# A change to a kernel

A Trainium2 kernel in Tile for eight cores. Each change is traced through the code before it is run; then its result is given, and at the end why.

## The inputs

From the reference program:

~~~python
kernel_name = 'mk_prb_d2_jaxref_r8_1bbb47'
~~~

The reference program's inputs, by name, type and shape, before any split over the cores:

~~~text
L0_attn_x: bfloat16 [2, 1024, 256]
L0_attn_Wq: bfloat16 [256, 256]
L0_attn_bq: bfloat16 [256]
L0_attn_Wk: bfloat16 [256, 64]
L0_attn_bk: bfloat16 [64]
L0_attn_Wv: bfloat16 [256, 64]
L0_attn_bv: bfloat16 [64]
L0_attn_Wo: bfloat16 [256, 256]
L0_attn_bo: bfloat16 [256]
L0_ffn_w_gating: bfloat16 [2, 256, 1024]
L0_ffn_w_linear: bfloat16 [1024, 256]
L1_attn_wq: bfloat16 [256, 256]
L1_attn_wk: bfloat16 [256, 256]
L1_attn_wv: bfloat16 [256, 256]
L1_attn_wo: bfloat16 [256, 256]
L1_attn_inv_freq: bfloat16 [8]
L1_ffn_w_gate_up: bfloat16 [2048, 256]
L1_ffn_w_proj: bfloat16 [256, 1024]
~~~

## The kernel

This version passes the check below. Parts that the changes do not touch are left out, as marked.

~~~python
import math
import ml_dtypes
import numpy as np
import concourse.bass as bass
from concourse import mybir
BF = mybir.dt.bfloat16
F32 = mybir.dt.float32
I32 = mybir.dt.int32
I16 = mybir.dt.int16
ALU = mybir.AluOpType
ACTF = mybir.ActivationFunctionType
AX = mybir.AxisListType
ALLC = ("core_a", "core_b", "hbm")
SHIFTROW = -56.0
BIG = 2.0 ** 100
NPAIR = 9
def input_shard_spec():
    return {
        "L0_attn_x": ("core_a", None, None),
        "L0_ffn_w_gating": (None, None, ALLC),
        "L0_ffn_w_linear": (ALLC, None),
        "L1_ffn_w_gate_up": (ALLC, None),
        "L1_ffn_w_proj": (None, ALLC),
        "L1_attn_wq": (ALLC, None),
        "L1_attn_wk": (ALLC, None),
        "L1_attn_wv": (ALLC, None),
        "L1_attn_wo": (ALLC, None),
    }
def _pair_block(j, i):
    return j - i if i <= j else i - j - 1
# ... lines 31 to 46 left out
def kernel(tc, ins, outs):
# ... lines 48 to 55 left out
    slot = np.arange(128) % 8
    onehot = (slot[None, :] == np.arange(8)[:, None]).astype(np.float32)
    msk = np.zeros((128, 706), np.float32)
    for j in range(4):
        msk[32 * j:32 * j + 8, 0:128] = onehot
        msk[32 * j:32 * j + 8, 128:640] = np.tile(-BIG * (1.0 - onehot), (1, 4))
# ... lines 62 to 66 left out
    wo_scr = nc.dram_tensor("wo_scr", [256, 256], BF)
    qkv_scr = [nc.dram_tensor("qkv_scr%d" % w, [256, 256], BF) for w in range(3)]
# ... lines 69 to 72 left out
    def ind(pj, i):
        return (pj * (-1) + (i + 7)) >> 3
    def block(pj, i):
        if i == 0:
            return pj
        if i >= 4:
            return pj * (-1) + (i - 1)
        t = ind(pj, i)
        return (pj + (-i)) + t * (pj * (-2) + (2 * i - 1))
    from contextlib import ExitStack
    with ExitStack() as es:
        sb = es.enter_context(tc.tile_pool(name="sb", bufs=1))
        wk_pool = es.enter_context(tc.tile_pool(name="wk", bufs=2))
        pP = es.enter_context(tc.tile_pool(name="pP", bufs=14))
        ps = es.enter_context(tc.tile_pool(name="ps", bufs=1, space=bass.MemoryType.PSUM))
        ET = mybir.EngineType
        es.enter_context(tc.manual_schedule(engines={ET.PE, ET.Activation, ET.DVE, ET.Pool}))
        def st_tile(shape, dt=F32, name="st"):
            return ps.tile(shape, dt, tag="st", bufs=3, name=name)
        def mm_tile(shape, dt=F32, name="mm"):
            return ps.tile(shape, dt, tag="mm", bufs=1, name=name)
        V = nc.vector
        S = nc.scalar
        G = nc.gpsimd
        PE = nc.tensor
        xs = sb.tile([128, NPAIR, 256], BF, name="xs")
        xin = ins["L0_attn_x"]
        def load_x(eng, pj, i):
            b = block(pj, i)
            if not isinstance(b, int):
                b = b.with_bounds(min_val=0, max_val=7)
            eng.dma_start(out=xs[:, i, :], in_=xin[0, bass.ds(b * 128, 128), :])
        tab = sb.tile([128, NPAIR, 18], F32, name="tab")
        cstt = sb.tile([128, 256], BF, name="cstt")
        wkv = sb.tile([128, 2, 128], BF, name="wkv")
        wq = sb.tile([128, 2, 256], BF, name="wq")
        brow = sb.tile([128, 640], BF, name="brow")
        wo = sb.tile([128, 2, 256], BF, name="wo")
        raw0 = sb.tile([128, 768], BF, name="raw0")
        raw1 = sb.tile([128, 768], BF, name="raw1")
        raw2 = sb.tile([128, 256], BF, name="raw2")
        epst = sb.tile([128, 1], F32, name="epst")
        V.memset(epst[:], 1e-5)
        dum = sb.tile([128, 4], F32, name="dum")
        S.activation(dum[:, 0:1], epst[:], ACTF.Sqrt)
        mhalf = sb.tile([128, 4], F32, name="mhalf")
        kpad = sb.tile([128, NPAIR, 8, 32], BF, name="kpad")
        S.memzero(brow[:])
        S.memzero(kpad[:, 1:8].rearrange("p a b d -> p (a b d)"))
        WQE = nc.gpsimd
# ... lines 123 to 141 left out
        G.dma_start(out=raw0[:, 512:768], in_=ins["L0_ffn_w_linear"][:, :])
# ... lines 143 to 150 left out
        mskt = sb.tile([128, 706], BF, name="mskt")
        nc.sync.dma_start(out=mskt[:], in_=msk_d[:, :])
        ident = cstt[:, 0:128]
        tri = cstt[:, 128:256]
        ones = sb.tile([128, 128], BF, name="ones")
        V.memset(ones[:], 0.0)
        V.memset(ones[0:1, :], 1.0)
        zrow = sb.tile([1, 128], BF, name="zrow")
        V.memset(zrow[:], 0.0)
        onec = sb.tile([128, 1], BF, name="onec")
        V.memset(onec[:], 1.0)
        qpad = sb.tile([128, 2, 8, 4, 32], BF, name="qpad")
# ... lines 163 to 168 left out
        mv = sb.tile([128, NPAIR, 2], F32, name="mv")
        rstd = sb.tile([128, NPAIR], F32, name="rstd")
        nmr = sb.tile([128, NPAIR], F32, name="nmr")
        xn = sb.tile([128, NPAIR, 256], BF, name="xn")
        xnT = sb.tile([128, NPAIR, 2, 128], BF, name="xnT")
        qT = sb.tile([128, 2, 2, 4, 128], BF, name="qT")
        kT = sb.tile([128, NPAIR, 2, 128], BF, name="kT")
        vab = sb.tile([128, NPAIR, 8, 18], BF, name="vab")
        qsel = sb.tile([128, 3, 2, 4, 128], BF, name="qsel")
        mA = tab[:, :, 16:17]
        mB = tab[:, :, 17:18]
        def stats(t):
            st6 = wk_pool.tile([128, 6], F32, tag="st6", bufs=4, name="st6")
            V.bn_stats(st6[:], xs[:, t, :])
            V.bn_aggr(mv[:, t, :], st6[:])
        def pool_rsqrt(dst, var, n, add):
            a = wk_pool.tile([128, n], F32, tag="nwa", name="nwa")
            G.tensor_scalar(out=a[:], in0=var, scalar1=1.0, scalar2=add, op0=ALU.mult, op1=ALU.add)
            G.tensor_tensor(out=dst, in0=a[:], in1=mhalf[:, 0:n], op=ALU.pow)
        def xnorm(eng, t, dst=None):
            eng.tensor_scalar(out=xn[:, t, :] if dst is None else dst, in0=xs[:, t, :], scalar1=mv[:, t, 0:1], scalar2=rstd[:, t:t + 1], op0=ALU.subtract, op1=ALU.mult)
        def swap_rope(src, tabs, dst, shape, tagp):
            t1 = wk_pool.tile([128] + shape, F32, tag=tagp + "1", name="t1")
            t2 = wk_pool.tile([128] + shape, F32, tag=tagp + "2", name="t2")
            V.tensor_tensor(out=t1[:], in0=src, in1=tabs(0, 8, 1), op=ALU.mult)
            ix = (slice(None),) * len(shape)
            for e in range(2):
                V.tensor_tensor(out=t2[ix + (slice(e, None, 2),)], in0=src[ix + (slice(1 - e, None, 2),)], in1=tabs(8 + e, 16, 2), op=ALU.mult)
            V.tensor_tensor(out=dst, in0=t1[:], in1=t2[:], op=ALU.add)
        def kv_mm(pk, a, t):
            for kc in range(2):
                PE.matmul(pk[:, a, 0:128], lhsT=xnT[:, t, kc, :], rhs=wkv[:, kc, :], start=(kc == 0), stop=False)
            PE.matmul(pk[:, a, 0:128], lhsT=ones[:], rhs=brow[:, 0:128], start=False, stop=True)
        def sl(t0, T, step):
            return slice(t0, t0 + (T - 1) * step + 1, step)
        def k_side(pk, t0, T, step):
            ts = sl(t0, T, step)
            kv = pk[:, 0:T, 0:64].rearrange("p t (h d) -> p t h d", d=8)
            swap_rope(kv, lambda a, b, st: tab[:, ts, a:b:st].unsqueeze(2).to_broadcast([128, T, 8, (b - a + st - 1) // st]), kpad[:, ts, :, 0:8], [T, 8, 8], "rk%d" % T)
        def v_side(pk, t0, T, step, halves):
            ts = sl(t0, T, step)
            vv = pk[:, 0:T, 64:128].rearrange("p t (h d) -> p t h d", d=8)
            if "A" in halves:
                V.tensor_tensor(out=vab[:, ts, :, 0:8], in0=vv, in1=mA[:, ts].unsqueeze(2).to_broadcast([128, T, 8, 8]), op=ALU.mult)
            if "B" in halves:
                V.tensor_tensor(out=vab[:, ts, :, 9:17], in0=vv, in1=mB[:, ts].unsqueeze(2).to_broadcast([128, T, 8, 8]), op=ALU.mult)
        def k_tr(ptk, a, t):
            for s in range(2):
                PE.transpose(ptk[:, a, s, :], kpad[:, t, 4 * s:4 * s + 4, :].rearrange("p j d -> p (j d)"), ident)
        pay0 = sb.tile([128, 768], BF, name="pay0")
        pay1 = sb.tile([128, 1024], BF, name="pay1")
        gat0 = sb.tile([128, 8, 768], BF, name="gat0")
        gat1 = sb.tile([128, 8, 1024], BF, name="gat1")
        def weights0_a():
            e = sb.tile([128, 768], BF, name="w8e")
            V.tensor_scalar(out=e[:].bitcast(I16), in0=raw0[:].bitcast(I16), scalar1=0x7F80, scalar2=None, op0=ALU.bitwise_and)
            V.tensor_scalar(out=e[:], in0=e[:], scalar1=float(2.0 ** -6), scalar2=1.5 * 2.0 ** 4, op0=ALU.max, op1=ALU.mult)
            w0[0] = e
        def weights0_b():
            e = w0[0]
            t = sb.tile([128, 768], BF, name="w8t")
            G.tensor_tensor(out=t[:], in0=raw0[:], in1=e[:], op=ALU.add)
            rs67()
            G.tensor_tensor(out=pay0[:], in0=t[:], in1=e[:], op=ALU.subtract)
            G.tensor_scalar(out=pay0[:, 512:768], in0=pay0[:, 512:768], scalar1=0.5, scalar2=1.0, op0=ALU.mult, op1=ALU.mult)
        own = (0, 8)
        for t in own:
            stats(t)
            S.activation(rstd[:, t:t + 1], mv[:, t, 1:2], ACTF.Sqrt, bias=epst[:])
        pt2 = mm_tile([128, 2, 2, 128], BF, name="pt2")
        for a, t in enumerate(own):
            V.reciprocal(rstd[:, t:t + 1], rstd[:, t:t + 1])
            xnorm(V, t)
            for c in range(2):
                PE.transpose(pt2[:, a, c, :], xn[:, t, c * 128:(c + 1) * 128], ident)
        V.tensor_copy(out=xnT[:, 0], in_=pt2[:, 0])
        S.copy(out=xnT[:, 8], in_=pt2[:, 1])
# ... lines 246 to 251 left out
        G.tensor_copy(out=vab[:, :, :, 8], in_=mA.to_broadcast([128, NPAIR, 8]))
        G.tensor_copy(out=vab[:, :, :, 17], in_=mB.to_broadcast([128, NPAIR, 8]))
        ffi = []
        xf = wk_pool.tile([128, 2, 256], F32, tag="xf", bufs=1, name="xf")
        for c, t in enumerate(own):
            xnorm(G, t, xf[:, c])
        wqp = wq[:].rearrange("p c (s j g d) -> p c s g j d", s=2, j=4, g=4)
        bqp = brow[:, 128:384].rearrange("p (s j g d) -> p s g j d", s=2, j=4, g=4)
        pa = [st_tile([128, 2, 512], F32, name="pa%d" % c) for c in range(2)]
        def q_mm(c):
            for s in range(2):
                o = pa[c][:, 1, 128 * s:128 * s + 128].rearrange("p (g j d) -> p g j d", g=4, j=4)
                for kc in range(2):
                    PE.matmul(o, lhsT=xnT[:, own[c], kc, :], rhs=wqp[:, kc, s], start=(kc == 0), stop=False)
                PE.matmul(o, lhsT=ones[:], rhs=bqp[:, s], start=False, stop=True)
        def kv_own(c):
            for kc in range(2):
                PE.matmul(pa[c][:, 0, 0:128], lhsT=xnT[:, own[c], kc, :], rhs=wkv[:, kc, :], start=(kc == 0), stop=False)
            PE.matmul(pa[c][:, 0, 0:128], lhsT=ones[:], rhs=brow[:, 0:128], start=False, stop=True)
        def q_rope(c, s0, n):
            swap_rope(pa[c][:, 1, 128 * s0:128 * s0 + 128 * n].rearrange("p (x d) -> p x d", d=8), lambda a, b, st: tab[:, own[c], a:b:st].unsqueeze(1).to_broadcast([128, 16 * n, (b - a + st - 1) // st]),
                      qpad[:, c, 4 * s0:4 * s0 + 4 * n, :, 0:8].rearrange("p x j d -> p (x j) d"), [16 * n, 8], "rq%d" % n)
        def k_own(c):
            kv = pa[c][:, 0, 0:64].rearrange("p (h d) -> p h d", d=8)
            swap_rope(kv, lambda x, y, st: tab[:, own[c], x:y:st].unsqueeze(1).to_broadcast([128, 8, (y - x + st - 1) // st]), kpad[:, own[c], :, 0:8], [8, 8], "rko")
        def v_own(c):
            V.tensor_tensor(out=vab[:, own[c], :, 9 * c:9 * c + 8], in0=pa[c][:, 0, 64:128].rearrange("p (h d) -> p h d", d=8), in1=(mB if c else mA)[:, own[c]].unsqueeze(1).to_broadcast([128, 8, 8]), op=ALU.mult)
        def q_tr(ptq, c, s0, n):
            for x in range(4 * s0, 4 * s0 + 4 * n):
                PE.transpose(ptq[:, x, :], qpad[:, c, x].rearrange("p j d -> p (j d)"), ident)
        w0 = {}
        kv_own(0)
# ... lines 284 to 287 left out
        ptk0 = ps.tile([128, 2, 128], BF, tag="acc", name="ptk0")
        k_tr(ptk0[:].unsqueeze(1), 0, 0)
        q_rope(0, 0, 1)
        ptq0 = mm_tile([128, 8, 128], BF, name="ptq0")
        q_tr(ptq0, 0, 0, 1)
        S.copy(out=kT[:, 0], in_=ptk0[:])
# ... lines 294 to 296 left out
        def own8a():
            q_tr(ptq0, 0, 1, 1)
            k_own(1)
            ptk8 = ps.tile([128, 2, 128], BF, tag="acc", name="ptk8")
            k_tr(ptk8[:].unsqueeze(1), 0, 8)
            q_rope(1, 0, 2)
            v_own(1)
            V.tensor_copy(out=qT[:, 0, 1], in_=ptq0[:, 4:8])
            V.tensor_copy(out=kT[:, 8], in_=ptk8[:])
            weights0_a()
            stats(6)
            stats(7)
        def own8b():
            ptq1 = mm_tile([128, 8, 128], BF, name="ptq1")
            q_tr(ptq1, 1, 0, 2)
            V.tensor_copy(out=qT[:, 1].rearrange("p s g n -> p (s g) n"), in_=ptq1[:])
        def rs67():
            pool_rsqrt(rstd[:, 6:8], mv[:, 6:8, 1], 2, 1e-5)
        def xn67():
            for t in (6, 7):
                xnorm(V, t)
        def q_select():
            for i in (1, 2, 3):
                ci = ind(pid_v, i).with_bounds(min_val=0, max_val=1)
                V.tensor_copy(out=qsel[:, i - 1].rearrange("p s g n -> p (s g n)"), in_=qT[:, bass.ds(ci, 1)].rearrange("p c s g n -> p (c s g n)"))
        oN = sb.tile([128, 2, 256], BF, name="oN")
        oT = sb.tile([128, 2, 256], BF, name="oT")
        last_pair = 3
        accs = {}
        def s_exp(m, s, i):
            sps = [st_tile([128, 2, 512], name="sp") for _ in range(2)]
            for j in range(4):
                if i == 0:
                    q_op = qT[32 * j:32 * j + 9, 0, s]
                elif i >= 4:
                    q_op = qT[32 * j:32 * j + 9, 1, s]
                else:
                    q_op = qsel[32 * j:32 * j + 9, i - 1, s]
                PE.matmul(sps[j // 2][:, j % 2, :], lhsT=kT[32 * j:32 * j + 9, i, s, :], rhs=q_op.rearrange("p g n -> p (g n)"), start=True, stop=True)
            Ps = []
            for jj in range(2):
                P = pP.tile([128, 2, 4, 128], BF, tag="P", name="P")
# ... lines 339 to 341 left out
        def mask(P, eng):
            eng.tensor_tensor(out=P[:].rearrange("p a g n -> p (a g) n"), in0=P[:].rearrange("p a g n -> p (a g) n"), in1=tri.unsqueeze(1).to_broadcast([128, 8, 128]), op=ALU.mult)
        def acc_init(s):
            accs[s] = ps.tile([128, 16, 18], F32, tag="acc", name="acc%d" % s)
            PE.matmul(accs[s][:].rearrange("p a b -> p (a b)"), lhsT=zrow[:], rhs=brow[0:1, 0:288], start=True, stop=False, skip_group_check=True)
        def pv(s, i, jj, P):
            lo, hi = (0, 9) if i == 0 else ((9, 18) if i >= 4 else (0, 18))
            for a in range(2):
                j = jj * 2 + a
                for g in range(4):
                    PE.matmul(accs[s][:, j * 4 + g, lo:hi], lhsT=P[:, a, g, :], rhs=vab[:, i, s * 4 + j, lo:hi], start=False, stop=(i == last_pair), skip_group_check=True)
        yo = [sb.tile([128, 256 + 4 * c], BF, name="yo%d" % c) for c in range(2)]
        def in_range(rec, n, k):
            t = wk_pool.tile([128, 32], F32, tag="okt", name="okt")
            V.tensor_scalar(out=t[:, 0:n], in0=rec, scalar1=1e-30, scalar2=None, op0=ALU.is_ge)
            V.scalar_tensor_tensor(out=t[:, 0:n], in0=rec, scalar=1e30, in1=t[:, 0:n], op0=ALU.is_le, op1=ALU.mult)
            V.tensor_reduce(out=yo[1][:, 256 + k:257 + k], in_=t[:, 0:n], axis=AX.X, op=ALU.min)
        recs = {}
        def attn_out(s):
            av = accs[s][:].rearrange("p h (c e) -> p h c e", c=2)
            rec = wk_pool.tile([128, 16, 2], F32, tag="rec", name="rec")
            recs[s] = rec
            V.reciprocal(rec[:], av[:, :, :, 8])
            for c in range(2):
                V.tensor_tensor(out=oN[:, c, 128 * s:128 * s + 128].rearrange("p (h d) -> p h d", d=8), in0=av[:, :, c, 0:8], in1=rec[:, :, c:c + 1].to_broadcast([128, 16, 8]), op=ALU.mult)
        def attn_tr(s, tile_fn):
            pto = tile_fn([128, 2, 128], BF, name="pto")
            for c in range(2):
                PE.transpose(pto[:, c, :], oN[:, c, 128 * s:128 * s + 128], ident)
            V.tensor_copy(out=oT[:, s, :], in_=pto[:].rearrange("p c n -> p (c n)"))
        ob = {}
        def o_tile(t0, shape, dt, name):
            if t0 == 4:
                return ps.tile(shape, dt, tag="acc", name=name)
            return mm_tile(shape, dt, name=name)
        def others_tr(t0, T):
            p = o_tile(t0, [128, T, 2, 128], BF, "pt2b")
            for a in range(T):
                for c in range(2):
                    PE.transpose(p[:, a, c, :], xn[:, t0 + a, c * 128:(c + 1) * 128], ident)
            ob[t0] = p
        def others_ev(t0, T):
            V.tensor_copy(out=xnT[:, t0:t0 + T], in_=ob[t0][:])
        def others_mm(t0, T):
            pk = o_tile(t0, [128, T, 128], F32, "pk")
            ob[t0] = pk
            for a in range(T):
                kv_mm(pk, a, t0 + a)
        def others_rope(t0, T):
            k_side(ob[t0], t0, T, 1)
            v_side(ob[t0], t0, T, 1, "AB" if t0 < 4 else "B")
        def others_kt(t0, T):
            ptk = o_tile(t0, [128, T, 2, 128], BF, "ptk")
            for a in range(T):
                k_tr(ptk, a, t0 + a)
            ob[t0] = ptk
        def others_ke(t0, T):
            V.tensor_copy(out=kT[:, t0:t0 + T], in_=ob[t0][:])
        def rs123():
            pool_rsqrt(rstd[:, 1:4], mv[:, 1:4, 1], 3, 1e-5)
        def others_xn():
            for t in (1, 2, 3):
                xnorm(V, t)
        hold = []
        def weights1():
            w3 = raw1[:].rearrange("p (g n) -> p g n", n=64)
            sc = sb.tile([128, 12], F32, name="sc")
            V.tensor_reduce(out=sc[:], in_=w3, axis=AX.X, op=ALU.add, apply_absolute_value=True)
            scb = sb.tile([128, 12], BF, name="scb")
            V.tensor_scalar(out=scb[:], in0=sc[:], scalar1=1.0 / 64.0, scalar2=1e-8, op0=ALU.mult, op1=ALU.max)
            hold.append(scb)
            rsc = sb.tile([128, 12], F32, name="rsc")
            V.reciprocal(rsc[:], scb[:])
            hold.append(rsc)
        def weights1_w():
            w3 = raw1[:].rearrange("p (g n) -> p g n", n=64)
            rsc = hold.pop()
            wn = sb.tile([128, 12, 64], F32, name="wn")
            G.tensor_tensor(out=wn[:], in0=w3, in1=rsc[:].unsqueeze(2).to_broadcast([128, 12, 64]), op=ALU.mult)
            hold.append(wn)
        def weights1_b():
            wn = hold[1]
            wa = sb.tile([128, 12, 64], BF, name="wa")
            wb = sb.tile([128, 12, 64], BF, name="wb")
            V.tensor_scalar(out=wa[:], in0=wn[:], scalar1=0.501953125, scalar2=None, op0=ALU.is_gt)
            V.tensor_scalar(out=wb[:], in0=wn[:], scalar1=-0.501953125, scalar2=None, op0=ALU.is_lt)
            G.tensor_tensor(out=wa[:], in0=wa[:], in1=wb[:], op=ALU.subtract)
            hold.append(wa)
        def weights1_c():
            what = sb.tile([128, 12, 64], BF, name="what")
            G.tensor_tensor(out=what[:], in0=hold[2][:], in1=hold[0][:].unsqueeze(2).to_broadcast([128, 12, 64]), op=ALU.mult)
            hold.append(what)
        def weights1_t():
            whf = hold[3][:].rearrange("p g n -> p (g n)")
            pt = mm_tile([128, 8, 128], BF, name="pt")
            for hb in range(2):
                for kc in range(2):
                    PE.transpose(pt[:, hb * 2 + kc, :], whf[:, hb * 256 + kc * 128:hb * 256 + kc * 128 + 128], ident)
            for dc in range(2):
                PE.transpose(pt[:, 4 + dc, :], whf[:, 512 + dc * 128:512 + dc * 128 + 128], ident)
            for kc in range(2):
                PE.transpose(pt[:, 6 + kc, :], raw2[:, kc * 128:kc * 128 + 128], ident)
            V.tensor_copy(out=pay1[:], in_=pt[:].rearrange("p a b -> p (a b)"))
        def gather0():
            with tc.collective(replica_groups=[list(range(8))], shared_outs=[gat0[:]], sems=1) as cc:
                (ra,) = cc.sems
                ia = cc.remote_dma_broadcast_einops(gat0[:], pay0[:], remote_sem=ra, repeat="R p f -> S p R f")
                cc.wait_inc(ra, ia, acquire=[gat0[:]])
        def gather1():
            with tc.collective(replica_groups=[list(range(8))], shared_outs=[gat1[:]], sems=1) as cc:
                (rb,) = cc.sems
                ib = cc.remote_dma_broadcast_einops(gat1[:], pay1[:], remote_sem=rb, repeat="R p f -> S p R f")
                cc.wait_inc(rb, ib, acquire=[gat1[:]])
# ... lines 455 to 459 left out
        wat2 = [sb.tile([128, 2, 256], BF, name="wat2_%d" % w) for w in range(3)]
        woT = sb.tile([128, 8, 256], BF, name="woT")
        def l1_weights():
            for w in (1, 0, 2):
                G.tensor_copy(out=wat2[w][:].rearrange("p k (r n) -> p r k n", r=8), in_=wat[:, :, :, w, :])
            for kc in range(2):
                nc.sync.dma_start(out=wo_scr[128 * kc:128 * kc + 128, :].rearrange("p (r n) -> p r n", r=8), in_=wat[:, :, kc, 3, :])
            for j in range(4):
                nc.sync.dma_start(out=woT[32 * j:32 * j + 32], in_=wo_scr[:, :].rearrange("(h p) o -> p h o", p=32))
        xq = sb.tile([128, 2, 256], BF, name="xq")
        xqT = sb.tile([128, 2, 256], BF, name="xqT")
        actq = sb.tile([128, 8, 256], BF, name="actq")
        def ffn0_in_e():
            e = wk_pool.tile([128, 2, 256], F32, tag="xe", bufs=1, name="xe")
            V.tensor_scalar(out=e[:].bitcast(I32), in0=xf[:].bitcast(I32), scalar1=0x7F800000, scalar2=None, op0=ALU.bitwise_and)
            V.tensor_scalar(out=e[:], in0=e[:], scalar1=2.0 ** -6, scalar2=1.5 * 2.0 ** 20, op0=ALU.max, op1=ALU.mult)
            ffi.append(e)
        def ffn0_in_g():
            e = ffi[0]
            G.tensor_tensor(out=xf[:], in0=xf[:], in1=e[:], op=ALU.add)
            G.tensor_tensor(out=xq[:], in0=xf[:], in1=e[:], op=ALU.subtract)
        def ffn0_in_t():
            ptx = mm_tile([128, 2, 2, 128], BF, name="ptx")
            for c in range(2):
                for kc in range(2):
                    PE.transpose(ptx[:, kc, c, :], xq[:, c, kc * 128:(kc + 1) * 128], ident)
            V.tensor_copy(out=xqT[:], in_=ptx[:].rearrange("p k c n -> p k (c n)"))
        gu0 = {}
        def ffn0_mm(h2, gu):
            pg = mm_tile([128, 2, 256], F32, name="pg")
            for a in range(2):
                hb = h2 * 2 + a
                for kc in range(2):
                    PE.matmul(pg[:, a, :], lhsT=wg[:, hb, gu, kc, :], rhs=xqT[:, kc, :], start=(kc == 0), stop=(kc == 1))
            dst = wk_pool.tile([128, 2, 256], BF, tag="gu%d" % gu, bufs=3 - gu, name="gu")
            gu0[(h2, gu)] = dst
            V.tensor_copy(out=dst[:], in_=pg[:])
        def ffn0_tanh(h2):
            gb = gu0[(h2, 0)]
            w1 = wk_pool.tile([128, 2, 256], BF, tag="w1", name="w1")
            G.tensor_tensor(out=w1[:], in0=gb[:], in1=gb[:], op=ALU.mult)
            G.tensor_scalar(out=w1[:], in0=w1[:], scalar1=0.044715, scalar2=1.0, op0=ALU.mult, op1=ALU.add)
            G.tensor_tensor(out=w1[:], in0=w1[:], in1=gb[:], op=ALU.mult)
            gu0[(h2, 3)] = w1
        def ffn0_tanh2(h2):
            th = wk_pool.tile([128, 2, 256], F32, tag="th", name="th")
            S.activation(th[:], gu0[(h2, 3)][:], ACTF.Tanh, scale=math.sqrt(2.0 / math.pi))
            gu0[(h2, 2)] = th
        def ffn0_act(h2):
            gb, ub, th = (gu0[(h2, x)] for x in range(3))
            g2 = wk_pool.tile([128, 2, 256], BF, tag="g2", name="g2")
            V.scalar_tensor_tensor(out=g2[:], in0=th[:], scalar=1.0, in1=gb[:], op0=ALU.add, op1=ALU.mult)
            V.tensor_tensor(out=g2[:], in0=g2[:], in1=ub[:], op=ALU.mult)
            e = wk_pool.tile([128, 512], BF, tag="a8e", name="e")
            gf = g2[:].rearrange("p a n -> p (a n)")
            V.tensor_scalar(out=e[:].bitcast(I16), in0=gf.bitcast(I16), scalar1=0x7F80, scalar2=None, op0=ALU.bitwise_and)
            V.tensor_scalar(out=e[:], in0=e[:], scalar1=2.0 ** -5, scalar2=1.5 * 2.0 ** 4, op0=ALU.max, op1=ALU.mult)
            gu0[(h2, 4)] = (gf, e)
        def ffn0_act_b(h2):
            gf, e = gu0[(h2, 4)]
            t = wk_pool.tile([128, 512], BF, tag="a8t", name="t")
            V.tensor_tensor(out=t[:], in0=gf, in1=e[:], op=ALU.add)
            V.tensor_tensor(out=actq[:, 2 * h2:2 * h2 + 2, :].rearrange("p a n -> p (a n)"), in0=t[:], in1=e[:], op=ALU.subtract)
        xw = {}
        def px_w(h2):
            if h2 == 0:
                xw[0] = st_tile([128, 2, 256], F32, name="px")
            px = xw[0]
            for c in range(2):
                for hb in (2 * h2, 2 * h2 + 1):
                    PE.matmul(px[:, c, :], lhsT=actq[:, hb, c * 128:(c + 1) * 128], rhs=wlin[:, hb, :], start=(hb == 0 and c == 0), stop=False, skip_group_check=True)
        def px_o(s):
            px = xw[0]
            for c in range(2):
                PE.matmul(px[:, c, :], lhsT=oT[:, s, c * 128:(c + 1) * 128], rhs=wo[:, s, :], start=False, stop=(s == 1), skip_group_check=True)
                if s == 0:
                    PE.matmul(px[:, c, :], lhsT=ones[:], rhs=brow[:, 384:640], start=False, stop=False, skip_group_check=True)
                    PE.matmul(px[:, c, :], lhsT=ident, rhs=xs[:, 8 * c, :], start=False, stop=False, skip_group_check=True)
        dg = {}
        dgpv = lambda m, jj: pv(seq[m][0], seq[m][1], jj, dg[m][jj])
        hooks = {
            0: [own8a, weights0_b],
            1: [own8b, lambda: others_tr(4, 2), gather0, lambda: others_ev(4, 2), xn67],
            2: [lambda: others_mm(4, 2), lambda: others_rope(4, 2), lambda: others_tr(6, 2), lambda: others_ev(6, 2), ffn0_in_e, ffn0_in_g],
            3: [lambda: others_kt(4, 2), lambda: others_mm(6, 2), lambda: others_ke(4, 2), lambda: others_rope(6, 2)],
            4: [lambda: acc_init(0), lambda: others_kt(6, 2), lambda: stats(1), lambda: others_ke(6, 2), lambda: stats(2), lambda: stats(3), rs123],
            5: [ffn0_in_t, lambda: mask(dg[0][0], V), lambda: mask(dg[0][1], V), others_xn, lambda: mask(dg[2][0], G)],
            6: [lambda: dgpv(0, 0), lambda: dgpv(0, 1), lambda: others_tr(1, 3), lambda: others_ev(1, 3), q_select, lambda: mask(dg[1][0], G)],
            7: [lambda: others_mm(1, 3), lambda: others_rope(1, 3), lambda: mask(dg[2][1], V), lambda: mask(dg[1][1], G)],
            8: [lambda: dgpv(2, 0), lambda: others_kt(1, 3), lambda: others_ke(1, 3), lambda: dgpv(2, 1), weights1, lambda: mask(dg[3][1], G)],
            9: [lambda: ffn0_mm(0, 0), weights1_w, lambda: ffn0_tanh(0)],
            10: [lambda: ffn0_mm(0, 1), weights1_b, lambda: mask(dg[3][0], V)],
            11: [lambda: ffn0_mm(1, 0), lambda: ffn0_tanh2(0), lambda: ffn0_tanh(1)],
            12: [lambda: ffn0_mm(1, 1), lambda: ffn0_act(0), weights1_c],
            13: [lambda: attn_out(0), lambda: ffn0_mm(2, 0), lambda: ffn0_act_b(0), lambda: ffn0_tanh2(1), lambda: ffn0_tanh(2)],
            14: [lambda: acc_init(1), lambda: dgpv(1, 0), lambda: ffn0_mm(3, 0), lambda: ffn0_act(1), lambda: ffn0_tanh(3)],
            15: [lambda: dgpv(1, 1), lambda: ffn0_mm(2, 1), lambda: ffn0_act_b(1), lambda: ffn0_tanh2(2)],
            16: [lambda: dgpv(3, 0), lambda: ffn0_mm(3, 1), lambda: ffn0_act(2), lambda: ffn0_act_b(2), lambda: ffn0_tanh2(3)],
            17: [weights1_t, gather1, lambda: dgpv(3, 1), lambda: px_w(0), lambda: ffn0_act(3), lambda: ffn0_act_b(3), l1_weights],
        }
        pre = {}
        seq = [(0, 0), (1, 0), (0, 8), (1, 8), (0, 4), (0, 5), (0, 6), (0, 7), (1, 4), (1, 5), (0, 1), (0, 2), (0, 3), (1, 6), (1, 7), (1, 1), (1, 2), (1, 3)]
        pend = []
        for m, (s, i) in enumerate(seq):
            for fn in pre.get(m, ()):
                fn()
            Ps = s_exp(m, s, i)
            if m < 4:
                dg[m] = Ps
            else:
                pend += [(s, i, jj, Ps[jj]) for jj in range(2)]
            n = 0
            while n < 4:
                due = [p for p in pend if p[0] in accs and p[3] not in Ps]
                if not due:
                    break
                p = due[0]
                pend.remove(p)
                pv(*p)
                n += 1
            for fn in hooks.get(m, ()):
                fn()
        S.activation(dum[:, 2:3], epst[:], ACTF.Sqrt)
        for p in pend:
            pv(*p)
        attn_out(1)
        attn_tr(0, mm_tile)
        px_w(1)
        px_w(2)
        px_o(0)
        px_w(3)
        attn_tr(1, st_tile)
        px_o(1)
        cache = {}
        def T(shape, dt, name):
            if name not in cache:
                cache[name] = sb.tile(shape, dt, name=name)
            return cache[name]
        def post(slow):
            px = xw[0]
            x1 = T([128, 2, 256], F32, "x1")
            mv1 = T([128, 2, 2], F32, "mv1")
            sts = [wk_pool.tile([128, 6], F32, tag="st6", bufs=4, name="st6b") for _ in range(2)]
            for c in range(2):
                V.bn_stats(sts[c][:], px[:, c, :])
            for c in range(2):
                V.bn_aggr(mv1[:, c, :], sts[c][:])
            rs1 = T([128, 2], F32, "rs1")
            S.activation(rs1[:], mv1[:, :, 1], ACTF.Sqrt, bias=epst[:])
# ... lines 609 to 612 left out
            pt3 = ps.tile([128, 2, 2, 128], BF, tag="acc", name="pt3")
            for c in range(2):
                V.tensor_scalar(out=xb[:, c, :], in0=px[:, c, :], scalar1=mv1[:, c, 0:1], scalar2=rs1[:, c:c + 1], op0=ALU.subtract, op1=ALU.mult)
                for kc in range(2):
                    PE.transpose(pt3[:, kc, c, :], xb[:, c, kc * 128:(kc + 1) * 128], ident)
            xbT = T([128, 2, 256], BF, "xbT")
            V.tensor_copy(out=xbT[:], in_=pt3[:].rearrange("p k c n -> p k (c n)"))
# ... lines 620 to 622 left out
            def qkv1(w, weng):
                pw = st_tile([128, 2, 256], F32, name="pwv")
                for b in range(2):
                    for kc in range(2):
                        PE.matmul(pw[:, b, :].rearrange("p (x c a) -> p x c a", c=2, a=4), lhsT=wat2[w][:, kc, 128 * b:128 * b + 128], rhs=xbp[:, kc], start=(kc == 0), stop=(kc == 1))
                if w == 1:
                    S.copy(out=qkvT[w][:], in_=pw[:])
                else:
                    V.tensor_copy(out=qkvT[w][:], in_=pw[:])
                weng.dma_start(out=qkv_scr[w].rearrange("(b p) t -> p b t", p=128), in_=qkvT[w][:])
            def q2_read(eng, w, j):
                eng.dma_start(out=q2[32 * j:32 * j + 16, w], in_=qkv_scr[w][:, 64 * j:64 * j + 64].rearrange("(h d) t -> d h t", d=16))
            vg = T([128, 32, 17], BF, "vg")
            V.memset(vg[:, :, 16:17], 1.0)
            if not slow:
                for s in range(2):
                    in_range(recs[s][:].rearrange("p h c -> p (h c)"), 32, s)
            par = T([128, 2], F32, "par")
            V.tensor_copy(out=par[:], in_=mskt[:, 704:706])
            hT = T([128, 8, 256], BF, "hT")
            h2T = T([128, 8, 256], BF, "h2T")
            def ffn1(b):
                pg = mm_tile([128, 2, 256], F32, name="pg1") if b % 2 else ps.tile([128, 2, 256], F32, tag="acc", name="pg1")
                for gu in range(2):
                    for kc in range(2):
                        PE.matmul(pg[:, gu, :], lhsT=wgu[:, gu * 4 + b // 2, b % 2, kc, :], rhs=xbT[:, kc, :], start=(kc == 0), stop=(kc == 1))
                th = wk_pool.tile([128, 256], F32, tag="th", name="th1")
                S.activation(th[:], pg[:, 0], ACTF.Tanh, scale=0.5)
                gg = wk_pool.tile([128, 256], F32, tag="xf", bufs=1, name="gg1")
                V.scalar_tensor_tensor(out=gg[:], in0=th[:], scalar=1.0, in1=pg[:, 0], op0=ALU.add, op1=ALU.mult)
                V.tensor_tensor(out=hT[:, b, :], in0=gg[:], in1=pg[:, 1], op=ALU.mult)
                G.tensor_tensor(out=h2T[:, b, :], in0=hT[:, b, :], in1=hT[:, b, :], op=ALU.mult)
            def lane(w, j, a, rows):
                return q2[32 * j:32 * j + rows, w].rearrange("p h t -> p (h t)")[:, a::8]
            P1 = {}
            def s1(c):
                tiles = [st_tile([128, 2, 4, 128], name="sp1") for _ in range(2)]
                for j in range(4):
                    PE.matmul(tiles[j // 2][:, j % 2].rearrange("p a n -> p (a n)"), lhsT=mskt[32 * j:32 * j + 8, 0:128], rhs=mskt[32 * j:32 * j + 8, 128:640], start=True, stop=False, skip_group_check=True)
                for a4 in range(4):
                    for j in range(4):
                        PE.matmul(tiles[j // 2][:, j % 2, a4, :], lhsT=lane(1, j, c * 4 + a4, 16), rhs=lane(0, j, c * 4 + a4, 16), start=False, stop=True, skip_group_check=True)
                P1[c] = []
                for jp in range(2):
                    P = pP.tile([128, 8, 128], BF, tag="P", name="P1")
                    S.activation(P[:], tiles[jp][:].rearrange("p a b n -> p (a b) n"), ACTF.Exp, scale=0.25)
                    P1[c].append(P)
            def s1_slow(c):
                tiles = [st_tile([128, 2, 4, 128], name="sp1") for _ in range(2)]
                for j in range(4):
                    PE.matmul(tiles[j // 2][:, j % 2].rearrange("p a n -> p (a n)"), lhsT=mskt[32 * j:32 * j + 8, 0:128], rhs=mskt[32 * j:32 * j + 8, 128:640], start=True, stop=False, skip_group_check=True)
                for a4 in range(4):
                    for j in range(4):
                        PE.matmul(tiles[j // 2][:, j % 2, a4, :], lhsT=lane(0, j, c * 4 + a4, 16), rhs=lane(1, j, c * 4 + a4, 16), start=False, stop=True, skip_group_check=True)
                P1[c] = []
                for jp in range(2):
                    Pq = pP.tile([128, 8, 128], BF, tag="P", name="Pq")
                    for jj in range(2):
                        mx = wk_pool.tile([128, 4], F32, tag="mx1", name="mx1")
                        V.tensor_reduce(out=mx[:], in_=tiles[jp][:, jj], axis=AX.X, op=ALU.max)
                        sm = wk_pool.tile([128, 4, 128], F32, tag="th", name="sm1")
                        V.tensor_tensor(out=sm[:], in0=tiles[jp][:, jj], in1=mx[:].unsqueeze(2).to_broadcast([128, 4, 128]), op=ALU.subtract)
                        S.activation(Pq[:, 4 * jj:4 * jj + 4], sm[:], ACTF.Exp, scale=0.25)
                    pq = mm_tile([128, 8, 128], BF, name="pq")
                    for x in range(8):
                        PE.transpose(pq[:, x, :], Pq[:, x, :], ident)
                    P = pP.tile([128, 8, 128], BF, tag="P", name="P1")
                    V.tensor_copy(out=P[:], in_=pq[:])
                    P1[c].append(P)
            def v_tr():
                pvst = st_tile([128, 2, 512], F32, name="pv01")
                pvs = [pvst[:, 0, 0:128], pvst[:, 1, 0:128], mm_tile([128, 128], F32, name="pv2")[:], ps.tile([128, 128], F32, tag="acc", name="pv3")[:]]
                for g in range(32):
                    j, a = g % 4, g // 4
                    PE.matmul(pvs[j][:, 16 * a:16 * a + 16], lhsT=lane(2, j, a, 16), rhs=ident[32 * j:32 * j + 16, 32 * j:32 * j + 16], start=True, stop=True)
                for j in range(4):
                    V.tensor_copy(out=vg[:, 8 * j:8 * j + 8, 0:16], in_=pvs[j].rearrange("p (a d) -> p a d", d=16))
            o2T = [T([128, 8, 8, 4], BF, "o2T%d" % c) for c in range(2)]
            rr = T([128, 2], F32, "rr")
            rv = T([128, 2], F32, "rv")
            eps = float(np.finfo(np.float32).eps)
            xf1 = T([128, 2, 256], F32, "xf1")
            obs = {}
            rng = []
            def pv1(c):
                po = st_tile([128, 16, 17], F32, name="po")
                for x in range(16):
                    PE.matmul(po[:, x, :], lhsT=P1[c][x // 8][:, x % 8, :], rhs=vg[:, (x // 4) * 8 + c * 4 + x % 4, :], start=True, stop=True)
                r2 = wk_pool.tile([128, 16, 1], F32, tag="r2", name="r2")
                V.reciprocal(r2[:], po[:, :, 16:17])
                if not slow:
                    rng.append((c, r2))
                ob = wk_pool.tile([128, 16, 32], BF, tag="ob", name="ob")
                for e in range(2):
                    V.scalar_tensor_tensor(out=ob[:, :, 16 * e:16 * e + 16], in0=po[:, :, 0:16], scalar=par[:, e:e + 1], in1=r2[:].to_broadcast([128, 16, 16]), op0=ALU.mult, op1=ALU.mult)
                obs[c] = ob
            def tr1(c):
                po2 = st_tile([128, 4, 64], F32, name="po2")
                for x in range(16):
                    j, a = x // 4, x % 4
                    PE.matmul(po2[32 * j:32 * j + 32, a, :], lhsT=obs[c][:, x, :], rhs=mskt[:, 640:704], start=True, stop=True)
                S.copy(out=o2T[c][:].rearrange("p h i a -> p a h i"), in_=po2[:].rearrange("p a (h i) -> p a h i", i=8))
            def ffn1_out(c):
                pf = mm_tile([128, 256], F32, name="pf")
                for b in range(8):
                    PE.matmul(pf[:], lhsT=hT[:, b, c * 128:(c + 1) * 128], rhs=wpr[:, b, :], start=(b == 0), stop=(b == 7))
                V.scalar_tensor_tensor(out=xf1[:, c, :], in0=pf[:], scalar=rr[:, c:c + 1], in1=x1[:, c, :], op0=ALU.mult, op1=ALU.add)
            def ffn1_norm():
                prr = ps.tile([128, 2], F32, tag="acc", name="prr")
                for c in range(2):
                    for b in range(8):
                        PE.matmul(prr[:, c:c + 1], lhsT=h2T[:, b, c * 128:(c + 1) * 128], rhs=onec[:], start=(b == 0), stop=(b == 7))
                V.tensor_scalar(out=rv[:], in0=prr[:], scalar1=1.0 / 1024.0, scalar2=4.0 * eps, op0=ALU.mult, op1=ALU.add)
                G.tensor_tensor(out=rr[:], in0=rv[:], in1=mhalf[:, 0:2], op=ALU.pow)
            def wo1(c):
                pws = st_tile([128, 256], F32, name="pw2")
                for h in range(8):
                    for j in range(4):
                        PE.matmul(pws[32 * j:32 * j + 32, :], lhsT=o2T[c][32 * j:32 * j + 32, h].rearrange("p i a -> p (i a)"), rhs=woT[32 * j:32 * j + 32, h, :], start=(h == 0), stop=(h == 7), skip_group_check=True)
                V.tensor_tensor(out=yo[c][:, 0:256], in0=pws[:], in1=xf1[:, c, :], op=ALU.add)
            def out1(c):
                n = 256 + 4 * c
                ev = T([128, 8, n], BF, "every%d" % c)
                with tc.collective(replica_groups=[list(range(8))], shared_outs=[ev[:]], sems=1) as cc:
                    inc = cc.remote_dma_broadcast_einops(ev[:], yo[c][:], remote_sem=cc.sems[0], repeat="R p f -> S p R f")
                    cc.wait_inc(cc.sems[0], inc, acquire=[ev[:]])
                for b in range(2):
                    e4 = ev[:, 4 * b:4 * b + 4, 0:256]
                    (nc.sync, nc.scalar if c else nc.sync)[b].dma_start(out=out[b, 512 * c:512 * c + 512, :].rearrange("(j p) n -> p j n", p=128), in_=e4[:, ::-1, :] if c else e4)
            qkv1(1, nc.sync)
            qkv1(0, nc.gpsimd)
            qkv1(2, nc.sync)
            for w in (1, 0):
                for j in range(4):
                    q2_read((nc.sync, nc.gpsimd)[j // 2], w, j)
            for j in range(4):
                q2_read((nc.sync, nc.gpsimd)[j // 2], 2, j)
            for b in range(6):
                ffn1(b)
            (s1_slow if slow else s1)(0)
            ffn1(6)
            ffn1(7)
            (s1_slow if slow else s1)(1)
            v_tr()
            ffn1_norm()
            ffn1_out(0)
            pv1(0)
            pv1(1)
            tr1(0)
            wo1(0)
            out1(0)
            tr1(1)
            for c, r2 in rng:
                in_range(r2[:].rearrange("p h c -> p (h c)"), 16, 2 + c)
            ffn1_out(1)
            wo1(1)
            out1(1)
        post(False)
        flags = cache["every1"][:, :, 256:260]
        pfl = ps.tile([1, 8, 4], F32, tag="acc", name="pfl")
        PE.matmul(pfl[:], lhsT=onec[:], rhs=flags, start=True, stop=True)
        tot = sb.tile([1, 1], F32, name="tot")
        V.tensor_reduce(out=tot[:], in_=pfl[:].rearrange("p a b -> p (a b)"), axis=AX.X, op=ALU.add)
        bad = sb.tile([1, 1], I32, name="bad")
        V.tensor_scalar(out=bad[:], in0=tot[:], scalar1=8.0 * 128.0 * 4.0 - 0.5, scalar2=None, op0=ALU.is_lt)
        bad_r = nc.values_load(bad[0:1, 0:1], min_val=0, max_val=1)
        def attn0_slow():
# ... lines 790 to 793 left out
            neg = wf[:, 512:640]
            ptm = mm_tile([128, 128], BF, name="ptm")
            PE.transpose(ptm[:], tri, ident)
            V.tensor_scalar(out=neg, in0=ptm[:], scalar1=1.0, scalar2=BIG, op0=ALU.subtract, op1=ALU.mult)
            V.tensor_scalar(out=pen[0], in0=tab[:, 0:4, 16], scalar1=1.0, scalar2=BIG, op0=ALU.subtract, op1=ALU.mult)
            V.tensor_scalar(out=pen[1], in0=tab[:, 1:9, 17], scalar1=1.0, scalar2=BIG, op0=ALU.subtract, op1=ALU.mult)
            for c in range(2):
                for i0 in ((0,), (1, 5))[c]:
                    for x in range(8):
                        sps = [st_tile([128, 2, 512], name="spm") for _ in range(2)]
                        for j in range(4):
                            PE.matmul(sps[j // 2][:, j % 2, :], lhsT=qT[32 * j:32 * j + 8, c, x // 4, x % 4, :], rhs=kT[32 * j:32 * j + 8, i0:i0 + 4, x // 4, :], start=True, stop=True)
                        for jj in range(2):
                            if i0 != 1:
                                o = 0 if c == 0 else 384
                                V.tensor_tensor(out=sps[jj][:, :, o:o + 128], in0=sps[jj][:, :, o:o + 128], in1=neg.unsqueeze(1).to_broadcast([128, 2, 128]), op=ALU.add)
                            V.tensor_reduce(out=rm[c][:, x, 2 * jj:2 * jj + 2, (0 if i0 != 5 else 4):(4 if i0 != 5 else 8)], in_=sps[jj][:].rearrange("p a (i k) -> p a i k", k=128), axis=AX.X, op=ALU.max)
                r = rm[c].rearrange("p x j i -> p (x j) i")
                V.tensor_tensor(out=r, in0=r, in1=pen[c].unsqueeze(1).to_broadcast([128, 32, 4 + 4 * c]), op=ALU.add)
                V.tensor_reduce(out=mx, in_=r, axis=AX.X, op=ALU.max)
                V.tensor_scalar(out=qpad[:, c, :, :, 8], in0=mx.rearrange("p (x j) -> p x j", j=4), scalar1=-1.0, scalar2=None, op0=ALU.mult)
                ptq = mm_tile([128, 8, 128], BF, name="ptqs")
                q_tr(ptq, c, 0, 2)
                V.tensor_copy(out=qT[:, c].rearrange("p s g n -> p (s g) n"), in_=ptq[:])
            q_select()
            for s in range(2):
# ... lines 820 to 826 left out
                attn_out(s)
                attn_tr(s, st_tile)
            for h2 in range(4):
                px_w(h2)
            for s in range(2):
                px_o(s)
        with tc.If(bad_r > 0, preferred_fallthrough_block=False):
            attn0_slow()
            post(True)
~~~

## The check

Each version is built for the chip and then run in the instruction-level simulator with its race detector on. The run must end, and the outputs must be finite and agree with the reference within bounds. A version can fail by a data race, a semaphore race, a deadlock, NaN or inf, wrong values, a read of memory that it has not written, or a refusal by the build. The simulator fills memory that was never written with NaN and refuses most reads of bytes that still belong to an earlier tile. Tile gives a tile its slot at its first write; tiles of one tag take their slots in the order in which the code first writes them, while other ready work may be reordered; a deadlock over slots is found when the kernel is built. The race detector takes semaphore waits and drains, with what follows from them, as order. Queue order serves between TensorE's matmuls and transposes, except in the row-tile case below; on another engine it does not order a compute instruction's write after an earlier compute instruction's read, whatever the distance. It also counts as data races, when nothing orders them, two engines on one PSUM bank and 32-partition quadrant, reads included; two matmuls from different row tiles of one tiling mode into one bank and quadrant; and two Pool instructions in which different Q7 cores both read or both write the same 16 partitions, the cores being counted from each operand's start partition. A wait on an engine's compute instruction covers its earlier compute instructions. Most reads of SBUF or PSUM bytes last written under another tensor's name are refused, padding included.

## Change 1, to the kernel above

~~~diff
--- before.py
+++ after.py
@@ -520,6 +520,9 @@
             t = wk_pool.tile([128, 512], BF, tag="a8t", name="t")
             V.tensor_tensor(out=t[:], in0=gf, in1=e[:], op=ALU.add)
             V.tensor_tensor(out=actq[:, 2 * h2:2 * h2 + 2, :].rearrange("p a n -> p (a n)"), in0=t[:], in1=e[:], op=ALU.subtract)
+        def warm(o, n):
+            for _ in range(n):
+                PE.matmul(o, lhsT=ident, rhs=pay0[:, 0:o.shape[1]], start=True, stop=True, skip_group_check=True)
         xw = {}
         def px_w(h2):
             if h2 == 0:
@@ -555,7 +558,7 @@
             14: [lambda: acc_init(1), lambda: dgpv(1, 0), lambda: ffn0_mm(3, 0), lambda: ffn0_act(1), lambda: ffn0_tanh(3)],
             15: [lambda: dgpv(1, 1), lambda: ffn0_mm(2, 1), lambda: ffn0_act_b(1), lambda: ffn0_tanh2(2)],
             16: [lambda: dgpv(3, 0), lambda: ffn0_mm(3, 1), lambda: ffn0_act(2), lambda: ffn0_act_b(2), lambda: ffn0_tanh2(3)],
-            17: [weights1_t, gather1, lambda: dgpv(3, 1), lambda: px_w(0), lambda: ffn0_act(3), lambda: ffn0_act_b(3), l1_weights],
+            17: [lambda: attn_tr(0, mm_tile), weights1_t, gather1, lambda: dgpv(3, 1), lambda: px_w(0), lambda: ffn0_act(3), lambda: ffn0_act_b(3), l1_weights],
         }
         pre = {}
         seq = [(0, 0), (1, 0), (0, 8), (1, 8), (0, 4), (0, 5), (0, 6), (0, 7), (1, 4), (1, 5), (0, 1), (0, 2), (0, 3), (1, 6), (1, 7), (1, 1), (1, 2), (1, 3)]
@@ -583,13 +586,13 @@
         for p in pend:
             pv(*p)
         attn_out(1)
-        attn_tr(0, mm_tile)
         px_w(1)
         px_w(2)
         px_o(0)
         px_w(3)
         attn_tr(1, st_tile)
         px_o(1)
+        warm(mm_tile([128, 512], F32, name="warm")[:], 6)
         cache = {}
         def T(shape, dt, name):
             if name not in cache:
@@ -641,6 +644,7 @@
             V.tensor_copy(out=par[:], in_=mskt[:, 704:706])
             hT = T([128, 8, 256], BF, "hT")
             h2T = T([128, 8, 256], BF, "h2T")
+            fh = {}
             def ffn1(b):
                 pg = mm_tile([128, 2, 256], F32, name="pg1") if b % 2 else ps.tile([128, 2, 256], F32, tag="acc", name="pg1")
                 for gu in range(2):
@@ -648,10 +652,15 @@
                         PE.matmul(pg[:, gu, :], lhsT=wgu[:, gu * 4 + b // 2, b % 2, kc, :], rhs=xbT[:, kc, :], start=(kc == 0), stop=(kc == 1))
                 th = wk_pool.tile([128, 256], F32, tag="th", name="th1")
                 S.activation(th[:], pg[:, 0], ACTF.Tanh, scale=0.5)
-                gg = wk_pool.tile([128, 256], F32, tag="xf", bufs=1, name="gg1")
+                gg = wk_pool.tile([128, 256], F32, tag="gg", name="gg1")
                 V.scalar_tensor_tensor(out=gg[:], in0=th[:], scalar=1.0, in1=pg[:, 0], op0=ALU.add, op1=ALU.mult)
-                V.tensor_tensor(out=hT[:, b, :], in0=gg[:], in1=pg[:, 1], op=ALU.mult)
-                G.tensor_tensor(out=h2T[:, b, :], in0=hT[:, b, :], in1=hT[:, b, :], op=ALU.mult)
+                ffn1_h(b - 1)
+                fh[b] = (gg, pg)
+            def ffn1_h(b):
+                if b in fh:
+                    gg, pg = fh.pop(b)
+                    V.tensor_tensor(out=hT[:, b, :], in0=gg[:], in1=pg[:, 1], op=ALU.mult)
+                    G.tensor_tensor(out=h2T[:, b, :], in0=hT[:, b, :], in1=hT[:, b, :], op=ALU.mult)
             def lane(w, j, a, rows):
                 return q2[32 * j:32 * j + rows, w].rearrange("p h t -> p (h t)")[:, a::8]
             P1 = {}
@@ -683,20 +692,19 @@
                         sm = wk_pool.tile([128, 4, 128], F32, tag="th", name="sm1")
                         V.tensor_tensor(out=sm[:], in0=tiles[jp][:, jj], in1=mx[:].unsqueeze(2).to_broadcast([128, 4, 128]), op=ALU.subtract)
                         S.activation(Pq[:, 4 * jj:4 * jj + 4], sm[:], ACTF.Exp, scale=0.25)
-                    pq = mm_tile([128, 8, 128], BF, name="pq")
+                    pq = st_tile([128, 8, 128], BF, name="pq")
                     for x in range(8):
                         PE.transpose(pq[:, x, :], Pq[:, x, :], ident)
                     P = pP.tile([128, 8, 128], BF, tag="P", name="P1")
                     V.tensor_copy(out=P[:], in_=pq[:])
                     P1[c].append(P)
-            def v_tr():
+            def v_tr(jp):
                 pvst = st_tile([128, 2, 512], F32, name="pv01")
-                pvs = [pvst[:, 0, 0:128], pvst[:, 1, 0:128], mm_tile([128, 128], F32, name="pv2")[:], ps.tile([128, 128], F32, tag="acc", name="pv3")[:]]
-                for g in range(32):
-                    j, a = g % 4, g // 4
-                    PE.matmul(pvs[j][:, 16 * a:16 * a + 16], lhsT=lane(2, j, a, 16), rhs=ident[32 * j:32 * j + 16, 32 * j:32 * j + 16], start=True, stop=True)
-                for j in range(4):
-                    V.tensor_copy(out=vg[:, 8 * j:8 * j + 8, 0:16], in_=pvs[j].rearrange("p (a d) -> p a d", d=16))
+                for a in range(8):
+                    for x in range(2):
+                        j = 2 * jp + x
+                        PE.matmul(pvst[:, x, 16 * a:16 * a + 16], lhsT=lane(2, j, a, 16), rhs=ident[32 * j:32 * j + 16, 32 * j:32 * j + 16], start=True, stop=True)
+                V.tensor_copy(out=vg[:, 16 * jp:16 * jp + 16, 0:16], in_=pvst[:, :, 0:128].rearrange("p x (a d) -> p x a d", d=16))
             o2T = [T([128, 8, 8, 4], BF, "o2T%d" % c) for c in range(2)]
             rr = T([128, 2], F32, "rr")
             rv = T([128, 2], F32, "rv")
@@ -761,9 +769,11 @@
                 ffn1(b)
             (s1_slow if slow else s1)(0)
             ffn1(6)
+            (s1_slow if slow else s1)(1)
             ffn1(7)
-            (s1_slow if slow else s1)(1)
-            v_tr()
+            ffn1_h(7)
+            v_tr(0)
+            v_tr(1)
             ffn1_norm()
             ffn1_out(0)
             pv1(0)
~~~

### Trace

1. The diff in order.
 - `warm(o, n)`: PE matmuls, `ident` by `pay0[:, 0:512]`, into a given PSUM tile.
 - Hook 17: `attn_tr(0, mm_tile)` moves ahead of `weights1_t`, touching tag mm, `oN`, `oT`.
 - After `px_o(1)`: a mm tile `warm`, [128, 512] F32, 6 matmuls.
 - `ffn1`: `gg` moves from tag xf (bufs=1) to tag gg (pool default 2). The `hT`/`h2T` products move to `ffn1_h`, run one block later.
 - `s1_slow`: `pq` moves from mm to st.
 - `v_tr(jp)`: two calls, each with one st tile of two banks and one copy into `vg`.
 - Call order: `s1(1)` before `ffn1(7)`, then `ffn1_h(7)`, `v_tr(0)`, `v_tr(1)`.

2. Moved `attn_tr(0)`. Is `oN[:, c, 0:128]` complete at hook 17? `attn_out(0)` in hook 13 writes both c for s=0. Nothing later writes those columns before the transposes; `attn_out(1)` writes columns 128:256. The mm tag (one slot) goes `pg` of `ffn0_mm(3, 1)` in hook 16, then `pto`, then `pt`. `pg` is released by `V.tensor_copy(out=dst[:], in_=pg[:])`, already issued. `pto` is released by the `oT` copy, which precedes the `pay1` copy on VectorE. No instruction waits on a later one. `px_o(0)` reads `oT[:, 0, :]` afterwards, and Tile adds the semaphore. Closed.

3. `warm`. Are the operands written, and is the size legal? `pay0` is 768 bf16 columns, all written by `weights0_b` in hook 0 (columns 512:768 rewritten in place). `0:512` is inside. `gather0` only reads `pay0`, so there is no conflict. The output is 512 x 4 = 2048 bytes, exactly one bank; the Trainium skill's PSUM page limits one matmul to one bank. Each matmul has `start=True`, so values stay finite and nothing accumulates.

4. Does an unread `warm` tile block the slot? Its accessors are six matmuls; the release follows the last. Before it, `pt` was released by the `pay1` copy. After it comes `pg1` of `ffn1(1)`, written by PE with K=128 like `warm`, hence no differing row tiles. PE queue order serves there. The `px` group is in an st slot, a different bank, so the `first_mm` clearing of `warm` cannot touch its bits. Closed.

5. `ffn1` deferral, first trips. b=0: `pg` in acc, `th`, `gg0`; `ffn1_h(-1)` finds no key; `fh[0]` stored. b=1: `pg` in mm, `gg1`, then `ffn1_h(0)` reads `gg0` and the acc bank. b=2: the acc matmul waits for `pg0`'s release, whose last reader was issued during b=1. `gg2` takes the slot of `gg0`, whose last reader is also `ffn1_h(0)`. Two live tiles, two slots: sufficient, no cycle.

6. Middle and last trips. b=5 runs `ffn1_h(4)` and leaves `fh[5]` in mm. Then `s1(0)`. b=6: acc was released by `ffn1_h(4)`; `ffn1_h(5)` runs. `s1(1)` then runs with `fh[6]` in acc, which it does not use. b=7: mm is free after `ffn1_h(5)`; `ffn1_h(6)` runs. The explicit `ffn1_h(7)` pops the last. All 8 blocks of `hT` and `h2T` are written before `ffn1_norm` and `ffn1_out(0)` read them. `prr` takes acc after `ffn1_h(6)`, and `pf` takes mm after `ffn1_h(7)`. `fh` is made anew in each `post`. Closed.

7. PSUM collision inside `ffn1`? ScalarE reads `pg[:, 0]` for tanh; the VectorE read of `pg[:, 0]` needs `th`, so it follows; the deferred `pg[:, 1]` read is later still. PE meanwhile fills the other tag's bank. Closed.

8. `pq` in `s1_slow`: had it remained in mm, `fh[5]` would hold the only slot during `s1_slow(0)`. With st there are three slots: `tiles[0]`, `tiles[1]` and `pq`. Is `px` still holding one? Its last printed readers are the `bn_stats` and the `xb` normalisation, before `qkv1` (some lines there are left out, but the passing `qkv1` cycles st tiles already). For jp=1 the second `pq` can take the slot of `tiles[0]`, whose reduces and subtracts precede it. `pq` is 8 x 128 x 2 = 2048 bytes, inside the 4 KiB slot. P tiles: two Pq and two P per c, against 14 slots. Closed.

9. `v_tr(jp)`, row tiles. jp=0: x=0 gives j=0 into bank 0 of the slot; x=1 gives j=1 into bank 1. jp=1: j=2 and j=3, in another tile. Each bank of a tile sees one row tile only, which matters because the PSUM page of the Trainium skill reports an error for two row tiles of one tiling mode in one bank and quadrant when nothing orders them. Slot reuse from `s1` tiles or between calls goes through ScalarE or VectorE readers, hence semaphores. Closed.

10. `v_tr`, values. For a=7, columns 112:128 are written, so `pvst[:, :, 0:128]` is fully written; columns 128:512 are never read. lhsT has 16 x 64 / 8 = 128 columns, so all 128 output partitions are covered. The destination index was 8j + a; now it is 16jp + 8x + a with j = 2jp + x, the same. `vg` 0:16 and 16:32 cover all 32 groups.

11. The copy's shapes: out is [128, 16, 16], in is [128, 2, 8, 16], not the same rank. Does the build refuse? Element counts agree at 256 per partition and row-major order agrees. `attn0_slow` pairs a `[128, 512]` matmul output with an `[8, 4, 128]` rhs, so one builder accepts unequal views; for `tensor_copy` the printed code always matches shapes, and the Trainium skill does not say. This remains an open risk. In hardware terms the input pattern has three free dims, steps 512, 16 and 1, which is ordinary; VectorE may read two banks of PSUM, as `S.activation` already does over `tiles[jp]`.

12. Space. Tag gg adds 2 x 1024 bytes per partition; tag xf stays for `xf` at 2048. The total cannot be formed, since several allocations are in left-out lines. PSUM is unchanged: 3 x 2 + 1 + 1 = 8 banks.

13. Weighing. Slot order, bank use, row tiles, coverage and operand writes all close. The riskiest new access is the deferred read of `pg[:, 1]` in a single-slot tag; it is closed by `ffn1_h(b - 1)` being issued before the next tile of the same tag is first written. What remains is a possible refusal: the unequal views in the `vg` copy, less so the 2 KiB of SBUF. Neither is shown by the code to fail. The forecast is a pass, with the build refusal as the main alternative.

Verdict before the run: it passes the check (chance of passing: 77 in 100).

### Result

The version passed the check.

## Why change 1 passed

A near version deadlocked:

~~~text
concourse.bass_interp.DeadlockException: Deadlock detected!
Tile pq_2590 (needed by I-2591, InstMatmult from kernel.py::697) is waiting for a slot of tag 'mm' of pool 'ps' (bufs=1); all of that tag's slots are held by pg1_2546.
If the tiles on a line above must be live at the same time, raise bufs= for their tag or give some of them another tag.
Core 0, ins I-2592, InstMatmult from kernel.py::697 deadlocked waiting for instruction I-2591, InstMatmult from kernel.py::697 to start in instruction I-2592
Core 0, ins I-2593, InstMatmult from kernel.py::697 deadlocked waiting for instruction I-2591, InstMatmult from kernel.py::697 to start in instruction I-2593
[cut]
~~~

From that version to this one:

~~~diff
--- before.py
+++ after.py
@@ -693,5 +693,5 @@
                         V.tensor_tensor(out=sm[:], in0=tiles[jp][:, jj], in1=mx[:].unsqueeze(2).to_broadcast([128, 4, 128]), op=ALU.subtract)
                         S.activation(Pq[:, 4 * jj:4 * jj + 4], sm[:], ACTF.Exp, scale=0.25)
-                    pq = mm_tile([128, 8, 128], BF, name="pq")
+                    pq = st_tile([128, 8, 128], BF, name="pq")
                     for x in range(8):
                         PE.transpose(pq[:, x, :], Pq[:, x, :], ident)
~~~

The tightest place is tag mm, which has `bufs=1`. The change holds a `pg1` tile across a block: `fh[b] = (gg, pg)` keeps `pg` until `ffn1_h(b)` reads `pg[:, 1]` in the next `ffn1`. The calls `for b in range(6): ffn1(b)` end with b=5, an odd block, so its `pg1` sits in mm. `s1_slow(0)` comes next in `post(True)`, and the read that frees that slot, `ffn1_h(5)`, comes only inside `ffn1(6)`, after it.

The near version still had `pq = mm_tile(...)`. Its transposes wait for the slot; the `V.tensor_copy(out=P[:], in_=pq[:])` behind them is issued on VectorE ahead of the `hT` product that would free it. The message says this: `pq_2590` waits for tag 'mm', "all of that tag's slots are held by pg1_2546".

With `pq = st_tile(...)` the tile draws on three slots. The two `tiles` take two; `pq` takes the third for jp=0, and for jp=1 it can take the slot of `tiles[0]`, whose last `tensor_tensor` read is already issued. Before the change, `ffn1` read both halves of `pg` before returning, which left mm free for `pq`. That slots are given in first-write order comes from the check's statement; that a `pg1` with a read outstanding keeps its slot comes from the message.

On a chip. No chip run of this version is shown, and a pass in the simulator leaves that open.

The trace in hindsight. The forecast was right. Step 8 decided it: it named `fh[5]` as holder of "the only slot during `s1_slow(0)`", the near version's message. Step 11's "the printed code always matches shapes" holds: the `qsel` copy rearranges its input to "p (c s g n)", so both sides are [128, 1024], and the `oT`, `qT`, `xqT` and `kT` copies match too. The pass settles step 11's doubt, unequal views of 256 elements per partition being accepted, and step 12's space doubt. Steps 8 and 12 rested partly on left-out lines.

To carry over. When a change defers the last read of a tile in a `bufs=1` tag past other calls, list every tile of that tag first written in between, in the rarely run arm as well, and check that none is needed before that read is issued.
